# A change to a kernel

A Trainium2 kernel in raw Bass. Each change is traced through the code before it is run; then its result is given, and at the end why.

## The inputs

The reference program's inputs, by name, type and shape:

~~~text
x: float32 [1250, 512]
src: int32 [20000]
dst: int32 [20000]
edge_attr_8: float32 [20000, 8]
edge_type_2: int32 [20000]
edge_weight: float32 [20000]
L0_gnn_weight: float32 [512, 512]
L0_gnn_bias: float32 [512]
L1_gnn_basis1: float32 [30, 512, 512]
L1_gnn_att1: float32 [2, 30]
L1_gnn_gate_w1: float32 [2, 512, 1]
L1_gnn_root1: float32 [512, 512]
L1_gnn_bias1: float32 [512]
L1_gnn_basis2: float32 [30, 512, 512]
L1_gnn_att2: float32 [2, 30]
L1_gnn_gate_w2: float32 [2, 512, 1]
L1_gnn_root2: float32 [512, 512]
L1_gnn_bias2: float32 [512]
L2_gnn_W: float32 [512, 512]
L2_gnn_b: float32 [512]
L3_gnn_Wq: float32 [512, 512]
L3_gnn_bq: float32 [512]
L3_gnn_Wk: float32 [512, 512]
L3_gnn_bk: float32 [512]
L3_gnn_Wv: float32 [512, 512]
L3_gnn_bv: float32 [512]
L3_gnn_Wo: float32 [512, 512]
L3_gnn_bo: float32 [512]
~~~

## The kernel

This version passes the check below. Parts that the changes do not touch are left out, as marked.

~~~python
from contextlib import ExitStack
import concourse.bass as bass
from concourse import mybir
F32 = mybir.dt.float32
F16 = mybir.dt.float16
BF16 = mybir.dt.bfloat16
I32 = mybir.dt.int32
ALU = mybir.AluOpType
ACT = mybir.ActivationFunctionType
AX = mybir.AxisListType
P = 128
NODES = 1250
NT = -(-NODES // P)
NN = NT * P
# ... lines 15 to 18 left out
CH = EDGES // EC
HALF = CH // 2
HEADS = 8
DK = D // HEADS
# ... lines 23 to 32 left out
FIXED = 4
MORE = 2
BIG = 1e30
QUADS = 2
RB = 256
NRB = NN // RB
STEPS = QUADS * NRB * NT
# ... lines 40 to 43 left out
BC = 8
# ... lines 45 to 55 left out
def gnn_resnorm(nc, a, out):
    ctx = ExitStack()
    with ctx:
        def sb(name, shape, dt):
            return ctx.enter_context(nc.sbuf_tensor(name, shape, dt))
        def sem(name):
            return ctx.enter_context(nc.semaphore(name))
        def dram(name, shape, dt):
            return nc.dram_tensor(name, shape, dt, kind="Internal").ap()
        bias_d = dram("bias_d", (DUMP + GC * P, HEADS), F32)
# ... lines 66 to 69 left out
        max_d = dram("max_d", (QUADS, NT * 4, P), F16)
# ... lines 71 to 86 left out
        qkb = sb("qkb", [DK, 2, HEADS], F32)
        w_b = W[:, :, :, :].rearrange("p a b c -> p (a b c)")
        r1 = R1[:, :]
        r1f = R1[:, :].bitcast(F32)
        r2 = R2[:, :]
        r3 = R3[:, :]
        CT = R1[:, :].rearrange("p (r k n) -> p r k n", r=2, k=NT)
        A16 = r2.bitcast(F16).rearrange("p (q k n) -> p q k n", q=2, k=NT)
# ... lines 95 to 111 left out
        key = r3[:, NT * D + 2 * NN:NT * D + 2 * NN + CH]
        o = 0
        def tmp(n):
# ... lines 115 to 117 left out
            return r1f[:, o - n:o]
# ... lines 119 to 149 left out
        SUPS = r1f[:, NT * NN - NT * D:NT * NN].bitcast(F16).rearrange("p (q k f) -> p q k f", q=2, k=NT)
        wst_first = r1f[:, NT * NN // 2 - 4 * D:NT * NN // 2].bitcast(F16).rearrange(
# ... lines 152 to 155 left out
        eq = r2[:, o:o + CH * CW // 2].bitcast(F16).rearrange("p (c w) -> p c w", c=CH)
        o += CH * CW // 2
        valA = r2[:, o:o + CH * MA // 2].bitcast(F16).rearrange("p (c m) -> p c m", m=MA)
        o += CH * MA // 2
        brow = r2[:, o:o + 2 * D].rearrange("p (a n) -> p a n", a=2)
# ... lines 161 to 169 left out
        BASIS_FIRST = [four(r2, NT * NN - (4 - n) * 4 * D) for n in range(4)]
        BASIS_1 = [four(w_b, 0), four(w_b, 4 * D), four(r3, NT * D), four(r3, NT * D + 4 * D)]
        BASIS_2 = [four(r2, 8 * D), four(r2, 12 * D)]
        wst_1 = staged(w_b, 8 * D)
        wst_2 = staged(r2, 16 * D)
# ... lines 175 to 178 left out
        def whole(at):
            return r2[:, at:at + FT * D].rearrange("p (f n) -> p f n", f=FT)
# ... lines 181 to 183 left out
        HT = r2[:, o:o + D]
        o += D
        bhl = r2[:, o:o + BC * HEADS].bitcast(F16).rearrange("p (c m) -> p c m", c=BC)
        o += BC * HEADS
        bramp = r2[:, o:o + GC * EC // 2].bitcast(F16)
        BM = r2[:, 0:GC * BC * EC // 2].bitcast(F16).rearrange("p (c e) -> p c e", c=BC)
        BMW = r2[:, GC * BC * EC // 2:GC * BC * EC].bitcast(F16).rearrange("p (c e) -> p c e", c=BC)
        BK = r2[:, FT * D:FT * D + 2 * BC * EC].rearrange("p (s n) -> p s n", s=2)
        o = FT * D
        def tmp2(n):
# ... lines 194 to 196 left out
            return r2[:, o - n:o]
# ... lines 198 to 204 left out
        o = 2 * HEADS * NN // 2 + NN // 2 + RB
        def kept(n):
# ... lines 207 to 209 left out
            return r2[:, o - n:o]
        attr = kept(CH * HEADS).rearrange("p (c h) -> p c h", h=HEADS)
        idx = kept(CH).bitcast(I32)
        bkey = kept(CH)
        bmax = kept(HEADS)
        bmax1 = kept(1)
        diag8 = kept(HEADS)
        first = kept(BC)
# ... lines 218 to 229 left out
        def halves(region, slot, n):
            return region[0:n, slot * HEADS * NN // 2:(slot + 1) * HEADS * NN // 2].bitcast(F16).rearrange(
                "p (h n) -> p h n", h=HEADS)
        QHH = halves(r2, 0, P)
        QL = halves(r2, 1, DK + 1)
        KHD = halves(r2, 1, P)[DK:P]
        KHL = halves(r3, 0, P)
        KH = halves(r3, 1, DK + 1)
        half = NT * NN // 2
        VA = r1f[:, 0:NT * D].rearrange("p (k h e) -> p k h e", k=NT, h=HEADS)
        o1 = NT * D
        mx = r1f[:, o1:o1 + NT * HEADS].rearrange("p (q k h) -> p q k h", q=QUADS, k=NT)
        mxk = r1f[:, o1 + 80:o1 + 160].rearrange("p (q m) -> p q m", q=QUADS)
        mxT = r1f[:, o1 + 160:o1 + 160 + P].bitcast(F16).rearrange("p (q n) -> p q n", q=QUADS)
        o1 += 160 + P
        mvs = r1f[:, o1:o1 + 2 * NT].rearrange("p (k u) -> p k u", u=2)
        rstds = r1f[:, o1 + 2 * NT:o1 + 3 * NT]
        o1 += 3 * NT
        rden = r1f[:, o1:o1 + QUADS * RB].rearrange("p (q r) -> p q r", q=QUADS)
        assert o1 + QUADS * RB <= half
        nmask = r1f[:, half:2 * half].bitcast(BF16).rearrange("p (i n) -> p i n", i=NT)
        o2 = HEADS * NN
        junk = r2[:, o2:o2 + NN // 2].bitcast(F16)
        negative = r2[0:DK, o2 + NN // 2 + P:o2 + NN // 2 + P + DK // 2].bitcast(F16)
# ... lines 254 to 260 stand in the diff
        PS = ctx.enter_context(nc.psum_tensor("PS", [P, 8, 512], F32))
        def mm_out(b, n, m=P):
            return PS[0:m, b, 0:n]
        edges_in = sem("edges_in")
        brow_zero = sem("brow_zero")
        const = sem("const")
        vs = sem("vs")
        ext_t = sem("ext_t")
        tab_out = sem("tab_out")
        tab_in = sem("tab_in")
        ready = sem("ready")
        b16_made = sem("b16_made")
        zero_made = sem("zero_made")
        zero_out = sem("zero_out")
        own_made = sem("own_made")
        hot_made = sem("hot_made")
        more_made = sem("more_made")
        more_used = sem("more_used")
# ... lines 279 to 354 left out
        qkl_made = sem("qkl_made")
        qk_copied = sem("qk_copied")
        k_copied = sem("k_copied")
        v_done = sem("v_done")
        v_made = sem("v_made")
        mt_done = sem("mt_done")
        nmask_made = sem("nmask_made")
        s_done = sem("s_done")
        s_used = sem("s_used")
        mxk_made = sem("mxk_made")
        mxt_done = sem("mxt_done")
        mx_made = sem("mx_made")
        mx_out = [sem(f"mx_out{q}") for q in range(QUADS)]
        mrow_in = [sem(f"mrow_in{q}") for q in range(QUADS)]
        kone_made = sem("kone_made")
        wo_in = sem("wo_in")
        bias_rd = [sem(f"bias_rd{i}") for i in range(NB)]
        st_done = sem("st_done")
# ... lines 373 to 378 stand in the diff
        y_made = sem("y_made")
        p_done = sem("p_done")
        r_made = sem("r_made")
        stats_made = sem("stats_made")
        std4_made = sem("std4_made")
        out_sem = sem("out_sem")
        block = ctx.enter_context(nc.Block())
        def within(v, least, most):
            return nc.s_assert_within(v, least, most,
                                      skip_runtime_bounds_check_because="made on the chip from chunk numbers")
        def tile_ranges(eng, t4):
            ap = tab[:, bass.ds(t4 * 4, 4)]
            _, vals = nc.values_load_multi_w_load_instructions(ap, engines=(eng.engine,), min_val=0,
                                                                max_val=2 ** 31 - 1)
            ranges = []
            for p in vals:
                first = within((p >> 8) & 255, 0, CH - FIXED - 1)
                end = within(first + (p & 255) + FIXED, FIXED + 1, CH)
                ranges.append((first, end, eng.snap(p >> 16)))
# ... lines 398 to 415 left out
                return [("v", FT + t // 3, t % 3)]
            return []
        def finished(o_, t):
            return [(kind, g) for kind, g, n in portions(o_, t) if n == 2]
        def lessened(o_, t):
            return [6 * (o_ + 1) + n for n, at in enumerate((4, 7, 9, 12, 15, 17)) if at == t and o_ < FT - 1]
        turns = [("q", g) for g in range(6)] + [("v", 0)]
        turns += [w for o_ in range(FT) for t in range(2 * NT) for w in finished(o_, t)] + [("m", 1)]
        turn_bank = [6, 7, 4, 5] + [6 + s % 2 for s in range(4, len(turns))]
        def BANK_OF(kind, g):
            return turn_bank[turns.index((kind, g))]
        def TURNED(i):
            return PS[:, 2 * (i % 2):2 * (i % 2) + 2, :].rearrange("p a b -> p (a b)").bitcast(F16)
        def mixes_of(i):
            return range(min(M0 + 3 * i, MIXES), min(M0 + 3 * i + 3, MIXES))
        def MIXED(m):
            return 2 if m % 2 == 0 else 5 if m < M0 else 0 if m < MIXES else 1
        def bias_at(n):
# ... lines 434 to 439 stand in the diff
        def _(sp):
            sp.dma_start(dcm_i[0:HALF, :, :], a["dst_c"].rearrange("(g c) e -> c g e", g=2)).then_inc(ends_in, 16)
            sp.dma_start(src_i, a["src_t"]).then_inc(edges_in, 16)
            sp.dma_start(dst_i, a["dst_t"]).then_inc(edges_in, 16)
            sp.dma_start(typ_i, a["type_t"]).then_inc(edges_in, 16)
            sp.dma_start(wgt, a["weight_t"]).then_inc(edges_in, 16)
            for i in range(2):
                sp.dma_start(gw[:, i, :, :], a[f"gate_w{i + 1}_t"].rearrange("p (t r) -> p t r", r=RELS)).then_inc(
                    small_in, 16)
            sp.dma_start(qkb[:, 0, :], a["bq_t"]).then_inc(small_in, 16)
            sp.dma_start(qkb[:, 1, :], a["bk_t"]).then_inc(small_in, 16)
            sp.wait_ge(brow_zero, 1)
            for n, name in enumerate(BIASES):
                sp.dma_start(brow[32 * (n % 4):32 * (n % 4) + 2, n // 4, :],
                             a[name].rearrange("(u n) -> u n", u=1).broadcast_to([2, D])).then_inc(small_in, 16)
            def load_basis(m):
                layer, s = divmod(m, MIXES)
                landed = basis2_in[m % 2] if layer else basis_in[m % 4]
# ... lines 458 to 555 left out
            def load_bias(t):
                rb, j = divmod(t, NT)
                n = HEADS * width(rb)
                sp.dma_start(BR[t % NB][:, 0:n], bias_d[0:DUMP, :].rearrange("(c r) h -> c (r h)", r=NN)[
                    j * P:(j + 1) * P, 2 * rb * BW:2 * rb * BW + n]).then_inc(bias_rd[t % NB], 16)
# ... lines 561 to 570 left out
            sp.wait_ge(s_used, NT * HEADS)
            load_bias(2)
            for t in range(NB, NRB * NT):
                sp.wait_ge(p_made, max(n + 1 for n in range(STEPS) if ORDER[n][0] == t - NB))
# ... lines 575 to 581 left out
        def _(pool):
# ... lines 583 to 622 left out
                pool.wait_ge(o_done, 4 + k)
                for n in range(ZE + ZB + 2 * k, ZE + ZB + 2 * k + 2):
                    zeros(n)
            pool.wait_ge(o_done, NT)
            pool.wait_ge(w_in[0], 16 * 4)
            for n in range(ZE + ZB + 8, ZF):
                zeros(n)
            pool.iota(bramp, [[-1, GC * EC]], base=GC * EC, channel_multiplier=0,
                      allow_small_or_imprecise_dtypes=True).then_inc(bramp_made, 1)
            pool.wait_ge(zero_out, 16 * ZF)
            for b in range(BATCHES):
                if b == BATCHES - 1:
                    pool.wait_ge(loops_out, NT)
                    pool.memset(KH[DK:DK + 1, :, :], MSCALE).then_inc(kone_made, 1)
                pool.wait_ge(bsl_made, b + 1)
                for c in range(b * BC, (b + 1) * BC):
                    if c and c % GC == 0:
                        pool.wait_ge(scattered, 16 * c)
# ... lines 641 to 646 stand in the diff
        def _(dve):
            V = nc.vector
            chain = [0]
            def step(ins):
                chain[0] += 1
                ins.then_inc(vs, 1)
                dve.wait_ge(vs, chain[0])
            dve.sem_inc(more_made, CH)
            dve.wait_ge(const, CONST)
            V.tensor_scalar(minus16, ident16[:, :], -1.0, None, ALU.mult).then_inc(minus_made, 1)
            V.memset(fix16[:, 0:96], 0.0)
            V.tensor_tensor(fix16[:, 96:128], ident16[:, 64:96], ident16[:, 96:128], ALU.subtract).then_inc(fix_made, 1)
            step(V.tensor_scalar(jpi[:, 1:2], jpi[:, 0:1], FT - 1, None, ALU.bitwise_and))
            step(V.tensor_copy(jp[:, 0:1], jpi[:, 1:2]))
            V.tensor_scalar(jmask, iota16[:, 0:FT], jp[:, 0:1], None, ALU.is_equal).then_inc(jmask_made, 1)
            V.memset(PS[:, 2, :], 0.0)
            V.memset(PS[:, 5, :], 0.0).then_inc(ps_zero, 1)
            dve.wait_ge(ends_in, 16)
# ... lines 665 to 672 left out
            step(V.tensor_scalar(bound[0:TT, 1:2], pidx[0:TT, :], float(CW), float(CW - 1), ALU.mult, ALU.add))
            step(V.tensor_scalar(ramp[0:TT, :], iota16[0:TT, 0:CH], -1.0, float(CH), ALU.mult, ALU.add))
# ... lines 675 to 681 left out
            step(V.tensor_scalar(lohi[0:TT, 0:1], lohi[0:TT, 0:1], -1.0, float(CH), ALU.mult, ALU.add))
            step(V.tensor_scalar(lohi[0:TT, 0:1], lohi[0:TT, 0:1], float(CH - FIXED - 1), None, ALU.min))
            step(V.tensor_scalar(ramp[0:TT, :], iota16[0:TT, 0:CH], 1.0, None, ALU.add))
            step(V.tensor_tensor(val[0:TT, :], cond[0:TT, :], ramp[0:TT, :], ALU.mult))
            step(V.tensor_reduce(lohi[0:TT, 1:2], val[0:TT, :], AX.X, ALU.max))
            step(V.scalar_tensor_tensor(lohi[0:TT, 1:2], lohi[0:TT, 0:1], float(FIXED + 1), lohi[0:TT, 1:2], ALU.add, ALU.max))
            V.scalar_tensor_tensor(visits[0:TT, :], lohi[0:TT, 1:2], -float(FIXED), lohi[0:TT, 0:1], ALU.add,
# ... lines 689 to 694 left out
            step(V.scalar_tensor_tensor(part_col[0:EC, :], parts[0:EC, :], -float(CW), part_col[0:EC, :], ALU.mult,
                                        ALU.add))
            for test, by in ((ALU.is_lt, -1.0), (ALU.is_ge, 1.0)):
                edge = 0.0 if by < 0 else float(CW)
                step(V.tensor_scalar(over[0:EC, :], part_col[0:EC, :], edge, by, test, ALU.mult))
                step(V.tensor_tensor(parts[0:EC, :], parts[0:EC, :], over[0:EC, :], ALU.add))
                step(V.scalar_tensor_tensor(part_col[0:EC, :], over[0:EC, :], -float(CW), part_col[0:EC, :], ALU.mult,
                                            ALU.add))
            step(V.scalar_tensor_tensor(key[0:EC, :], parts[0:EC, :], float(NN), rowf[0:EC, :], ALU.mult, ALU.add))
# ... lines 704 to 708 left out
            step(V.tensor_tensor(bound[0:TT, 0:1], PS[0:TT, 3, 0:1], lohi[0:TT, 1:2], ALU.subtract))
            step(V.tensor_scalar(bound[0:TT, 0:1], bound[0:TT, 0:1], float(CH), None, ALU.add))
# ... lines 711 to 730 left out
            V.memset(PS[:, 2, NODES - 2 * D:NN - 2 * D], 0.0)
            V.memset(PS[:, 5, NODES - 2 * D:NN - 2 * D], 0.0).then_inc(pad_zero, 1)
            dve.wait_ge(tab_in, 16)
            def make(rng, t4, j):
                lo, hi, off = rng
                def fixed(m):
                    V.tensor_scalar(hot[0:EC, FIXED * (j % 2) + m, 0:NODES], iota16[0:EC, 0:NODES], base[0:EC, bass.ds(t4, 1), j],
                                    key[0:EC, bass.ds(lo + m, 1)], ALU.add, ALU.is_equal).then_inc(hot_made, 1)
                dve.wait_ge(built, t4 * 4 + (j + 1))
                fixed(0)
                with dve.Fori(lo + FIXED, hi) as c:
                    v = c + off
                    dve.wait_ge(more_used, v + 1)
                    V.tensor_scalar(flat(more[0:EC, bass.ds(v & (MORE - 1), 1), 0:NODES]), iota16[0:EC, 0:NODES],
                                    base[0:EC, bass.ds(t4, 1), j], key[0:EC, bass.ds(c, 1)], ALU.add,
# ... lines 746 to 757 left out
            step(V.tensor_reduce(lowrow, ident[:, :].rearrange("p (g u) -> p g u", u=32)[:, :, 1], AX.X, ALU.add))
            step(V.tensor_scalar(lowrow, lowrow, -1.0, None, ALU.mult))
            step(V.tensor_copy(b16[:, :, :], brow))
            V.scalar_tensor_tensor(b16[:, :, :], b16[:, :, :], lowrow, brow, ALU.mult, ALU.add).then_inc(b16_made, 1)
            with dve.Fori(1, NT) as t4:
                windows(t4)
            def turned_low(n, i):
                dve.wait_ge(xth_made, (n - 1) * NT + i + 1)
                V.tensor_tensor(XT16[:, 1, :, i * P:(i + 1) * P],
                                PS[:, 6 + i % 2, :].rearrange("p (a b) -> p a b", a=FT),
# ... lines 768 to 777 left out
            def norm(s, i):
# ... lines 779 to 781 left out
                if s == 3:
                    V.scalar_tensor_tensor(x, z, dis[:, i:i + 1], x, ALU.mult, ALU.add).then_inc(o_used, 1)
                else:
                    V.tensor_tensor(x, z, x, ALU.add).then_inc(o_used, 1)
# ... lines 786 to 810 left out
            for k in range(1, NT):
                z_low(1, k)
                if k == 2:
# ... lines 814 to 816 left out
                    V.scalar_tensor_tensor(bdf[0:HALF, :, :], bdf[0:HALF, :, :], float(NN), bsf[0:HALF, :, :],
                                           ALU.mult, ALU.add).then_inc(keyc_made, 1)
                    V.tensor_copy(bkey[0:EC, :], bdst_t[0:EC, :])
                    step(V.tensor_copy(btf[0:EC, :], bsrc_t[0:EC, :]))
                    V.scalar_tensor_tensor(bkey[0:EC, :], bkey[0:EC, :], float(NN), btf[0:EC, :],
                                           ALU.mult, ALU.add).then_inc(bkey_made, 1)
                if k == 3:
                    V.tensor_reduce(bmax[0:EC, :], attr[0:EC, :, :].rearrange("p c h -> p h c"), AX.X,
                                    ALU.max).then_inc(bmax_made, 1)
                    for e in range(GC):
                        V.tensor_scalar(own_ramp[:, e:e + 1], pidx, -1.0, float((GC - e) * EC), ALU.mult, ALU.add)
                    for e in range(GC):
                        ins = V.tensor_scalar(own_dump[:, e:e + 1], pidx, float(DUMP + e * P), None, ALU.add)
# ... lines 830 to 832 left out
                if k == 5:
                    split_low(0)
                    dve.wait_ge(bmt_done, 1)
                    step(V.tensor_reduce(bmax1[0:HEADS, :], mm_out(7, EC, HEADS), AX.X, ALU.max))
                    V.tensor_scalar(diag8[0:HEADS, :], ident[0:HEADS, 0:HEADS], bmax1[0:HEADS, :], None,
                                    ALU.mult).then_inc(bdiag_made, 1)
                if k == 7:
                    dve.wait_ge(bmb_done, 1)
                    V.tensor_tensor(attr[0:EC, :, :], attr[0:EC, :, :],
                                    PS[0:EC, 6, 0:HEADS].rearrange("p (u h) -> p u h", u=1).broadcast_to(
                                        [EC, CH, HEADS]), ALU.subtract).then_inc(bdiff_made, 1)
            def matched(b, lows=()):
# ... lines 845 to 863 left out
                step(V.tensor_reduce(first[0:EC, :], BMW[0:EC, :, :], AX.X, ALU.max))
                low()
                step(V.tensor_scalar(bhl[0:EC, :, 0:HEADS], attr[0:EC, cs, :], BSCALE, None, ALU.mult))
                V.scalar_tensor_tensor(bhl[0:EC, :, HEADS:], attr[0:EC, cs, :], BSCALE, bhl[0:EC, :, 0:HEADS],
                                       ALU.mult, ALU.subtract).then_inc(bhl_made, 1)
                V.tensor_tensor(notrep[0:EC, :].rearrange("p (g i) -> p g i", i=GC),
                                first[0:EC, :].rearrange("p (g i) -> p g i", i=GC),
# ... lines 871 to 877 left out
                step(V.tensor_tensor(idx[0:EC, cs], moved[0:EC, :], bkey[0:EC, cs], ALU.add))
                low()
            def summed_low(b):
                cs = slice(b * BC, (b + 1) * BC)
                dve.wait_ge(bsh_made, b + 1)
                V.tensor_tensor(attr[0:EC, cs, :],
                                PS[0:EC, 0, 0:16 * BC].rearrange("p (c m) -> p c m", c=BC)[:, :, HEADS:],
                                attr[0:EC, cs, :], ALU.add).then_inc(bsl_made, 1)
# ... lines 886 to 898 left out
            def summed_counts(i):
                dve.wait_ge(o_done, 2 * NT + i + 1)
                cols = slice(i * P, (i + 1) * P)
                step(V.tensor_tensor(CT[:, 0, :, cols], CT[:, 0, :, cols], CT[:, 1, :, cols], ALU.add))
                blk = CT[:, 0, i, cols]
                V.tensor_tensor(blk, blk, ident16[:, :], ALU.add).then_inc(csum_made, 1)
# ... lines 905 to 914 left out
            V.tensor_copy(degs, PS[:, 3, 32:32 + NT]).then_inc(deg_copied, 1)
# ... lines 916 to 940 left out
            def row_max(idx):
# ... lines 942 to 944 left out
                V.tensor_tensor_reduce(out=junk[:, 0:NODES],
                                       in0=PS[:, b0:b0 + 3, :].rearrange("p a b -> p (a b)")[:, 0:NODES],
                                       in1=nmask[:, i, 0:NODES], scale=1.0, scalar=-3e38, op0=ALU.add, op1=ALU.max,
# ... lines 948 to 952 left out
            def max_turned(q):
                dve.wait_ge(mxt_done, q + 1)
                V.tensor_scalar(mxT[0:NT * 4, q, :], mm_out(BANK_OF("m", q), P, NT * 4), -1.0 / MSCALE, None, ALU.mult).then_inc(
                    mx_made, 1)
            for i in range(NT):
                neighbours(i)
            dve.wait_ge(nmask_made, NT)
            for o_ in range(FT):
                for t in range(2 * NT):
                    if o_ == 2 and t == 0:
                        max_kept(0)
                    row_max(o_ * 2 * NT + t)
                    if o_ == FT - 1 and t == 1:
                        max_turned(0)
            max_kept(1)
            max_turned(1)
            def weigh(n):
                t, q = ORDER[n]
# ... lines 971 to 982 stand in the diff
                V.tensor_scalar(rden[:, :, 0:w], PS[:, 6, :].rearrange("p (q r) -> p q r", q=QUADS)[:, :, 0:w], 1e-30,
                                None, ALU.max).then_inc(den_read, 1)
            def inverted(rb, q, half):
                lo, hi = half * RB // 2, min((half + 1) * RB // 2, width(rb))
                dve.wait_ge(den_read, rb + 1)
                V.reciprocal(rden[:, q, lo:hi], rden[:, q, lo:hi]).then_inc(rden_made, 1)
            def divided(rb, q):
                n = rb * QUADS + q
                dve.wait_ge(rden_made, 2 * (n + 1))
                w = width(rb)
                y = yT[:, 2 * q:2 * q + 2, rb * RB:rb * RB + w]
                dve.wait_ge(y_read, n + 1)
                V.tensor_tensor(y, y, rden[:, q, 0:w].rearrange("p (u r) -> p u r", u=1).broadcast_to([P, 2, w]),
                                ALU.mult).then_inc(y_made, 1)
            def residual(i):
                dve.wait_ge(p_done, i + 1)
                V.tensor_tensor(X[:, i, :], mm_out(7, D), X[:, i, :], ALU.add).then_inc(r_made, 1)
                dve.wait_ge(r_made, i + 1)
                step(V.bn_stats(bns, X[:, i, :]))
                V.bn_aggr(mvs[:, i, :], bns).then_inc(stats_made, 1)
            def normalised(k, lo, hi):
                dve.wait_ge(std4_made, k + 1)
                step(V.reciprocal(rstds[:, lo:hi], rstds[:, lo:hi]))
                for i in range(lo, hi):
                    V.tensor_scalar(X[:, i, :], X[:, i, :], mvs[:, i, 0:1], rstds[:, i:i + 1], ALU.subtract,
                                    ALU.mult).then_inc(x_made, 1)
# ... lines 1009 to 1023 stand in the diff
                    inverted(NRB - 1, q, half)
                divided(NRB - 1, q)
            normalised(0, 0, 2 * (NRB - 1))
            for i in range(2 * (NRB - 1), NT):
                residual(i)
            normalised(1, 2 * (NRB - 1), NT)
        @block.scalar
        def _(act):
            S = nc.scalar
            for i in range(2):
                act.dma_start(attin[0:BJ, RELS * i:RELS * (i + 1)], a[f"att{i + 1}_r"]).then_inc(att_in, 16)
            for i in range(2):
                lo, hi = i * NT // 2, (i + 1) * NT // 2
                act.dma_start(XTP[:, lo:hi, :, :].rearrange("p k f n -> p (k f n)"),
                              a["xt"][:, lo * D:hi * D]).then_inc(xtp_in[i], 16)
                if i == 0:
                    act.dma_start(W0P.rearrange("p f n -> p (f n)"), a["W0"]).then_inc(w0_in, 16)
# ... lines 1041 to 1047 left out
            for i in range(2 * RELS):
                ins = S.activation(attbd[0:BJ, i // RELS, i % RELS, :], jmask[0:BJ, :], ACT.Copy,
# ... lines 1050 to 1058 left out
            def first_high(i):
                act.wait_ge(sup_done, i + 1)
                S.activation(SUPS[:, 0, i, :], mm_out(6 + i % 2, D), ACT.Copy).then_inc(suph_made, 1)
            def first_low(i):
                act.wait_ge(sup_less, i + 1)
                S.activation(SUPS[:, 1, i, :], mm_out(6 + i % 2, D), ACT.Copy).then_inc(sup_made, 1)
            def first_mix_high(m):
# ... lines 1066 to 1068 left out
                S.activation(WST(m)[:, m % 2, 0, :], mm_out(MIXED(m), D), ACT.Copy).then_inc(wh_made, 1)
            def first_mix_low(m):
                act.wait_ge(w_less, m + 1)
                S.activation(WST(m)[:, m % 2, 1, :], mm_out(MIXED(m), D), ACT.Copy).then_inc(wl_made, 1)
# ... lines 1073 to 1087 left out
            with act.Fori(0, NT) as t4:
                for j in range(4):
                    act.wait_ge(built, t4 * 4 + (j + 3))
                    act.wait_ge(stored[j], t4 * 48 + 48)
                    banks = PS[:, 3 * (j % 2):3 * (j % 2) + 3, :].rearrange("p a b -> p (a b)")
                    S.activation(stage16[:, j, :], banks[:, 0:NN], ACT.Copy).then_inc(copied, 1)
                    act.wait_ge(fixed_up, t4 * 4 + (j + 1))
                    S.activation(flat(A16[32 * j:32 * j + 32, 1, bass.ds(t4, 1), :]), banks[96:128, 0:NN],
# ... lines 1096 to 1099 left out
            def transposed(n, i):
                act.wait_ge(xt_done, (n - 1) * NT + i + 1)
                S.activation(XT16[:, 0, :, i * P:(i + 1) * P],
                             PS[:, 6 + i % 2, :].rearrange("p (a b) -> p a b", a=FT), ACT.Copy).then_inc(xth_made, 1)
            def mixed_high(m):
# ... lines 1105 to 1108 left out
                S.activation(WST(m)[:, h, 0, :], mm_out(MIXED(m), D), ACT.Copy).then_inc(wh_made, 1)
                if h == 0 and m % MIXES and m != M0:
                    mix_stored(g - 1)
            def split_high(n):
# ... lines 1113 to 1122 left out
                S.activation(W16[:, slot, 0, :, :], src, ACT.Copy).then_inc(w16h_made, 1)
            def deviation(s, i):
                act.wait_ge(var_made, NORMS[s] * NT + i + 1)
                S.activation(std, mv[:, 1:2], ACT.Sqrt, bias=eps).then_inc(std_made, 1)
            def gates_opened(layer, lo, hi):
# ... lines 1128 to 1130 left out
                S.activation(gate[:, lo:hi, :].rearrange("p a b -> p (a b)"), PS[:, 3, RELS * lo:RELS * hi],
                             ACT.Sigmoid).then_inc(gate_made, 1)
                act.wait_ge(gate_made, 2 * layer + 1 + (lo > 0))
            def z_high(s, k):
                for r in range(ZRELS[s]):
# ... lines 1136 to 1138 left out
                    S.activation(Z[:, r, 0, k, :], mm_out(zi % 2, D), ACT.Copy, scale=scale).then_inc(zh_made, 1)
# ... lines 1140 to 1153 left out
            for k in range(2, NT):
# ... lines 1155 to 1157 left out
                if k == 7:
                    act.wait_ge(bdiff_made, 1)
                    S.activation(attr[0:EC, :, :], attr[0:EC, :, :], ACT.Exp).then_inc(bexp_made, 1)
            def hidden(i):
# ... lines 1162 to 1164 left out
                S.activation(HT, mm_out(4 + i % 2, D), ACT.Relu).then_inc(h_made, 1)
            def summed_high(b):
                act.wait_ge(bsum_done, b + 1)
                S.activation(attr[0:EC, b * BC:(b + 1) * BC, :],
                             PS[0:EC, 0, 0:16 * BC].rearrange("p (c m) -> p c m", c=BC)[:, :, 0:HEADS],
# ... lines 1170 to 1198 left out
            S.activation(dis, degs, ACT.Sqrt).then_inc(dis_sqrt, 1)
# ... lines 1200 to 1214 left out
            def high_part(g):
# ... lines 1216 to 1218 left out
                for e in range(2):
                    h = 2 * o_ + e
                    ins = S.activation((QHH, KHL)[which][0:DK, h, lo:hi],
                                       PS[DK * e:DK * (e + 1), BANK_OF("q", g), 0:hi - lo],
                                       ACT.Identity, bias=qkb[:, which, h:h + 1])
                ins.then_inc(qkh_made, 1)
            def low_part(g):
# ... lines 1226 to 1228 left out
                for e in range(2):
                    h = 2 * o_ + e
                    low = KHL[DK:P, h, lo:hi] if which else QL[0:DK, h, lo:hi]
                    ins = S.activation(low, PS[DK * e:DK * (e + 1), BANK_OF("q", g), 0:hi - lo], ACT.Identity,
                                       bias=qkb[:, which, h:h + 1])
                ins.then_inc(qkl_made, 1)
            def value(i):
                act.wait_ge(v_done, i + 1)
                S.activation(VA[:, i, :, :].rearrange("p h e -> p (h e)"), mm_out(BANK_OF("v", i), D),
# ... lines 1238 to 1243 left out
            value(0)
            for o_ in range(FT):
                for t in range(2 * NT):
                    for g in lessened(o_, t):
                        low_part(g)
                    for kind, g in finished(o_, t):
                        if kind == "q":
                            high_part(g)
                        elif kind == "v":
                            value(g)
            act.wait_ge(s_used, NT * HEADS)
            def y_kept(rb, q):
                n = rb * QUADS + q
                act.wait_ge(pv_done, QUADS * NT * rb + QUADS * (NT - 1) + q + 1)
                w = width(rb)
                S.activation(yT[:, 2 * q:2 * q + 2, rb * RB:rb * RB + w],
                             PS[:, 4 + q, :].rearrange("p (e r) -> p e r", e=2)[:, :, 0:w], ACT.Copy).then_inc(y_read, 1)
# ... lines 1261 to 1270 stand in the diff
                    y_kept(rb - 1, m)
            for q in range(QUADS):
                y_kept(NRB - 1, q)
            def deviations(k, lo, hi):
                act.wait_ge(stats_made, hi)
                S.activation(rstds[:, lo:hi], mvs[:, lo:hi, 1], ACT.Sqrt, bias=eps).then_inc(std4_made, 1)
            deviations(0, 0, 2 * (NRB - 1))
            deviations(1, 2 * (NRB - 1), NT)
        @block.tensor
        def _(pe):
            T = nc.tensor
            pe.wait_ge(const, CONST)
            pe.wait_ge(ready, 1)
            T.matmul(mm_out(0, 4 * HALF, TT), ones[0:HALF, 0:TT], diag4[0:HALF, :, :].rearrange("p a b -> p (a b)"),
                     start=True, stop=True).then_inc(ext_t, 1)
            def mix(m):
                layer = m // MIXES
# ... lines 1288 to 1293 left out
                for c in range(4):
                    ins = T.matmul(PS[32 * c:32 * c + RELS * FT, MIXED(m), :],
                                   attbd[0:BJ, layer, :, :].rearrange("p r j -> p (r j)"),
                                   BASIS(m)[0:BJ, c, :], start=True, stop=True, skip_group_check=True)
                ins.then_inc(w_done, 1)
            def first_mix_less(m):
                pe.wait_ge(wh_made, m + 1)
                T.matmul(mm_out(MIXED(m), D), minus16[:, :], WST(m)[:, m % 2, 0, :], start=False, stop=True,
                         skip_group_check=True).then_inc(w_less, 1)
            def first_support(i):
# ... lines 1304 to 1307 left out
                for f in range(FT):
                    ins = T.matmul(mm_out(6 + i % 2, D), XTP[:, i, f, :], W0P[:, f, :], start=f == 0, stop=f == FT - 1)
                ins.then_inc(sup_done, 1)
            def first_less(i):
                pe.wait_ge(suph_made, i + 1)
                T.matmul(mm_out(6 + i % 2, D), minus16[:, :], SUPS[:, 0, i, :], start=False, stop=True,
                         skip_group_check=True).then_inc(sup_less, 1)
            pe.wait_ge(w0_in, 16)
            pe.wait_ge(minus_made, 1)
            for i in range(NT + 1):
                if i < NT:
                    first_support(i)
                if i == 1:
                    pe.wait_ge(ready, 2)
                    T.matmul(mm_out(3, 1, TT), upper[0:TT, :], visits[0:TT, :], start=True, stop=True).then_inc(ext_t, 1)
# ... lines 1323 to 1336 left out
            def fix(t4, j):
                pe.wait_ge(copied, t4 * 4 + (j + 1))
                for b, (p0, p1) in enumerate(REAL):
                    ins = T.matmul(mm_out(3 * (j % 2) + b, p1 - p0), fix16[:, :], stage16[:, j, p0:p1], start=False,
                                   stop=True, skip_group_check=True)
                ins.then_inc(fixed_up, 1)
            def build(rng, j, t4, first):
                lo, hi, off = rng
                def visit(c, hots, first):
                    for b, (p0, p1) in enumerate(REAL):
                        ins = T.matmul(mm_out(3 * (j % 2) + b, p1 - p0),
                                       own[0:EC, bass.ds(c, 1), :, :].rearrange("p c m w -> p (c m w)"),
                                       hots(p0, p1), start=first, stop=True, skip_group_check=True)
# ... lines 1350 to 1362 left out
                elif not first:
# ... lines 1364 to 1375 left out
            def turn(n, i):
# ... lines 1377 to 1382 left out
                for f in range(FT):
                    src = HT[:, f * P:(f + 1) * P] if n == 2 else X[:, i, f * P:(f + 1) * P]
                    ins = T.transpose(PS[:, 6 + i % 2, f * P:(f + 1) * P], src, ident[:, :])
                ins.then_inc(xt_done, 1)
            def gates(layer, i):
# ... lines 1388 to 1392 left out
                for n, (p, q) in enumerate(THREE):
                    for f in range(FT):
                        ins = T.matmul(PS[:, 3, RELS * i:RELS * (i + 1)], XT16[:, p, f, i * P:(i + 1) * P],
                                       gw16[:, q, layer, f, :], start=n == 0 and f == 0, stop=n == 2 and f == FT - 1)
                ins.then_inc(gate_done, 1)
            def z_tile(s, k):
                pe.wait_ge(xt_made, (s - 1) * NT + k + 1)
                for r in range(ZRELS[s]):
# ... lines 1401 to 1405 left out
                    if s == 3:
                        bias, one = bias_at(3)
                        terms.append((one, bias))
                    for n, (lhs, rhs) in enumerate(terms):
                        ins = T.matmul(mm_out(zi % 2, D), lhs, rhs, start=n == 0, stop=n == len(terms) - 1)
                    ins.then_inc(zz_done, 1)
            def out_tile(s, i, mixes=()):
# ... lines 1413 to 1419 left out
                bias, one = bias_at(s)
                if s == 0:
                    terms = [(A16[:, p, k, rows], SUP[:, q, k, :]) for p, q in THREE for k in range(NT)]
                    terms.append((one, bias))
                elif s == 3:
                    terms = [(CT[:, 0, k, rows], Z[:, 0, q, k, :]) for k in range(NT) for q in range(2)]
                else:
                    terms = [(XT16[:, p, f, rows], W16[:, 2, q, f, :]) for p, q in THREE for f in range(FT)]
                    terms.append((one, bias))
# ... lines 1429 to 1431 left out
                for n, (lhs, rhs) in enumerate(terms):
                    ins = T.matmul(mm_out(4 + i % 2, D), lhs, rhs, start=n == 0, stop=n == len(terms) - 1)
# ... lines 1434 to 1456 left out
            for k in range(2, NT):
                z_tile(1, k)
                if k == 4:
                    pe.wait_ge(bmax_made, 1)
                    T.transpose(mm_out(7, EC, HEADS), bmax[0:EC, :], ident[0:EC, 0:EC]).then_inc(bmt_done, 1)
                if k == 6:
                    pe.wait_ge(bdiag_made, 1)
                    T.matmul(mm_out(6, HEADS, EC), ones[0:HEADS, 0:EC], diag8[0:HEADS, :], start=True,
                             stop=True).then_inc(bmb_done, 1)
            def summed(b):
# ... lines 1467 to 1469 left out
                for c in range(BC):
                    for i in range(GC):
                        ins = T.matmul(PS[0:EC, 0, 16 * c:16 * c + 16],
# ... lines 1473 to 1495 left out
            def degrees(i):
                pe.wait_ge(csum_made, i + 1)
                for k in range(NT):
                    ins = T.matmul(PS[:, 3, 32 + i:33 + i], CT[:, 0, k, i * P:(i + 1) * P], ones16[:, 0:1],
# ... lines 1500 to 1531 left out
            def turn_free(kind, g):
                s = turns.index((kind, g))
                held = [r for r in range(s) if turn_bank[r] == turn_bank[s]]
                if held:
                    last, n = turns[held[-1]]
                    if last == "q":
                        pe.wait_ge(qkl_made, n + 1)
                    elif last == "v":
# ... lines 1540 to 1542 left out
            def queries_keys(g, n):
# ... lines 1544 to 1548 left out
                for f in range(FT):
                    ins = T.matmul(mm_out(BANK_OF("q", g), hi - lo), W16[:, 1 + which, q, f, o_ * P:(o_ + 1) * P],
# ... lines 1551 to 1556 left out
            def less_high(g):
# ... lines 1558 to 1560 left out
                for e in range(2):
                    ins = T.matmul(PS[DK * e:DK * (e + 1), BANK_OF("q", g), 0:hi - lo], negative,
                                   (QHH, KHL)[which][0:DK, 2 * o_ + e, lo:hi], start=False, stop=True,
                                   skip_group_check=True)
                ins.then_inc(ql_done, 1)
            def values(i, n):
# ... lines 1567 to 1570 left out
                for f in range(FT):
                    T.matmul(mm_out(bank, D), XT16[:, p, f, i * P:(i + 1) * P], W16[:, 0, q, f, :],
                             start=n == 0 and f == 0, stop=False)
                if n == 2:
                    bias, one = bias_at(4)
                    T.matmul(mm_out(bank, D), one, bias, start=False, stop=True).then_inc(v_done, 1)
            def neighbours(i):
                if i >= 2:
                    pe.wait_ge(nmask_made, i - 1)
                for k in range(NT):
                    ins = T.transpose(TURNED(i)[:, k * P:(k + 1) * P], CT[:, 0, k, i * P:(i + 1) * P], ident16[:, :])
                ins.then_inc(mt_done, 1)
            def max_scores(idx):
# ... lines 1584 to 1589 left out
                for b, (lo, hi) in enumerate(REAL):
                    queries, keys = lower if (idx + b) % 2 else upper
                    ins = T.matmul(mm_out(3 * (idx % 2) + b, hi - lo), queries, keys[:, lo:hi], start=True, stop=True)
                ins.then_inc(s_done, 1)
            def max_turned(q):
                turn_free("m", q)
                pe.wait_ge(mxk_made, q + 1)
                T.transpose(mm_out(BANK_OF("m", q), P, NT * 4), mxk[:, q, :], ident[:, :]).then_inc(mxt_done, 1)
# ... lines 1598 to 1603 left out
            for g in range(6):
                less_high(g)
                neighbours(g + 2)
                if g in (0, 2, 3):
                    queries_keys_whole(3 + (0, 2, 3).index(g))
# ... lines 1609 to 1628 left out
            def scores(n):
                t, q = ORDER[n]
# ... lines 1631 to 1633 left out
                if n in (0, NB):
                    pe.wait_ge(mrow_in[q], 16)
                if n < 2:
                    pe.wait_ge(s_used, NT * HEADS - 1 + n)
                w = width(rb)
                cols = slice(rb * RB, rb * RB + w)
                for i in range(4):
                    h = 4 * q + i
                    for k, (key, query) in enumerate(((KHL, QHH), (KH, QL))):
                        ins = T.matmul(PS[:, 2 * (n % 2) + i // 2, (i % 2) * RB:(i % 2) * RB + w],
                                       key[:, h, j * P:(j + 1) * P], query[:, h, cols], start=k == 0, stop=k == 1)
                ins.then_inc(st_done, 1)
            def weighted(n):
                t, q = ORDER[n]
                rb, j = divmod(t, NT)
                w = width(rb)
                pe.wait_ge(p_made, n + 1)
                if j == 0 and rb:
# ... lines 1652 to 1667 stand in the diff
                    pe.wait_ge(r_made, i)
                for t in range(FT):
                    T.matmul(mm_out(7, D), yT[:, t, i * P:(i + 1) * P], Wo[:, t, :], start=t == 0, stop=False)
                bias, one = bias_at(5)
                T.matmul(mm_out(7, D), one, bias, start=False, stop=True).then_inc(p_done, 1)
            pe.wait_ge(kone_made, 1)
            pe.wait_ge(k_copied, 16 * FT)
            pe.wait_ge(qkl_made, 6 * FT)
            scores(0)
            max_turned(1)
            scores(1)
            pe.wait_ge(v_made, NT)
            pe.wait_ge(mx_made, 2)
            for n in range(STEPS):
# ... lines 1682 to 1692 stand in the diff
    import numpy as np
    import concourse.bacc as bacc
    from concourse.bass_utils import run_bass_kernel_spmd
    nc = bacc.Bacc("TRN2", target_bir_lowering=False, num_devices=1)
    i = {k: np.asarray(v) for k, v in inputs.items()}
    def tiles(w):
        return w.reshape(FT, P, D).transpose(1, 0, 2).reshape(P, FT * D)
    def rows(v):
        return np.concatenate([v, np.zeros((P - v.shape[0],) + v.shape[1:], v.dtype)])
    nodes = np.concatenate([i["x"], np.zeros((NN - NODES, D), i["x"].dtype)]).reshape(NT, P, D)
    laid = {
        "x": nodes.transpose(1, 0, 2).reshape(P, NT * D),
        "xt": nodes.reshape(NT, P, FT, P).transpose(3, 0, 2, 1).reshape(P, NT * D),
        "src_t": rows(i["src"].reshape(CH, EC).T),
        "dst_t": rows(i["dst"].reshape(CH, EC).T),
        "dst_c": i["dst"].reshape(CH, EC),
        "src_c": i["src"].reshape(CH, EC),
        "type_t": rows(i["edge_type_2"].reshape(CH, EC).T),
        "weight_t": rows(i["edge_weight"].reshape(CH, EC).T),
        "attr_t": rows(i["edge_attr_8"].reshape(CH, EC, HEADS).transpose(1, 0, 2)),
        "W0": tiles(i["L0_gnn_weight"]),
        "b0": i["L0_gnn_bias"],
        "W2": tiles(i["L2_gnn_W"].T),
        "b2": i["L2_gnn_b"],
        "bq_t": i["L3_gnn_bq"].reshape(HEADS, DK).T,
        "bk_t": i["L3_gnn_bk"].reshape(HEADS, DK).T,
# ... lines 1719 to 1724 left out
    for n in (1, 2):
        basis = i[f"L1_gnn_basis{n}"].reshape(BASES, FT, MIXES, 4, D).transpose(0, 1, 2, 3, 4).reshape(BJ, MIXES, 4 * D)
        laid[f"basis{n}_s"] = rows(basis).transpose(1, 0, 2)
        laid[f"att{n}_r"] = np.repeat(i[f"L1_gnn_att{n}"].T, FT, axis=0)
# ... lines 1729 to 1739 left out
~~~

## The check

Each version is built for the chip and then run in the instruction-level simulator with its race detector on. The run must end, and the outputs must be finite and agree with the reference within bounds. A version can fail by a data race, a semaphore race, a deadlock, NaN or inf, wrong values, a read of memory that it has not written, or a refusal by the build. The simulator fills memory that was never written with NaN and refuses most reads of bytes that still belong to an earlier tile. The race detector takes semaphore waits and drains, with what follows from them, as order. Queue order serves between TensorE's matmuls and transposes, except in the row-tile case below; on another engine it does not order a compute instruction's write after an earlier compute instruction's read, whatever the distance. It also counts as data races, when nothing orders them, two engines on one PSUM bank and 32-partition quadrant, reads included; two matmuls from different row tiles of one tiling mode into one bank and quadrant; and two Pool instructions in which different Q7 cores both read or both write the same 16 partitions, the cores being counted from each operand's start partition. A wait on an engine's compute instruction covers its earlier compute instructions. Most reads of SBUF or PSUM bytes last written under another tensor's name are refused, padding included.

## Change 1, to the kernel above

~~~diff
--- before.py
+++ after.py
@@ -254,7 +254,9 @@
         yT = XT
         BW = 4 * RB
         BR = [w_b[:, 0:2 * BW], w_b[:, 2 * BW:4 * BW], r1f[:, half:half + 2 * BW]]
-        ER = r1f[:, half + 2 * BW:half + 6 * BW].rearrange("p (s n) -> p s n", s=4)
+        ERS = [r1f[:, half + (2 + n) * BW:half + (3 + n) * BW] for n in range(4)]
+        ERS += [r2[:, HEADS * NN + n * BW:HEADS * NN + (n + 1) * BW] for n in range(2)]
+        NE = len(ERS)
         assert 6 * BW <= half
         NB = len(BR)
         Wo = W[:, 2, :, :]
@@ -373,6 +375,8 @@
         e_made = sem("e_made")
         p_made = sem("p_made")
         pv_done = sem("pv_done")
+        summed_up = [sem(f"summed_up{q}") for q in range(QUADS)]
+        den_done = sem("den_done")
         den_read = sem("den_read")
         rden_made = sem("rden_made")
         y_read = sem("y_read")
@@ -434,6 +438,13 @@
             return b16[32 * (n % 4):32 * (n % 4) + 2, n // 4, :], ones16[32 * (n % 4):32 * (n % 4) + 2, :]
         ORDER = [(t, q) for q in range(QUADS) for t in range(NB)]
         ORDER += [(t, q) for t in range(NB, NRB * NT) for q in range(QUADS)]
+        PAIRS = sorted(((ORDER.index((rb * NT + 2 * p, q)), ORDER.index((rb * NT + 2 * p + 1, q)))
+                        for rb in range(NRB) for p in range(NT // 2) for q in range(QUADS)
+                        if (rb, p) != (NRB - 1, NT // 2 - 1)), key=lambda pair: pair[1])
+        def pair_added(k):
+            q = ORDER[PAIRS[k][0]][1]
+            return summed_up[q], 16 * sum(ORDER[n][1] == q for n, last in PAIRS[0:k + 1])
+        SINGLE = [n for n in range(STEPS) if not any(n in pair for pair in PAIRS)]
         def width(rb):
             return min(RB, NODES - rb * RB)
         @block.sync
@@ -641,6 +652,10 @@
                     pool.indirect_dma_start(bias_d, bass.IndirectOffsetOnAxis(ap=idx[:, c:c + 1], axis=0),
                                             attr[:, c, :], None, bounds_check=DUMP + GC * P - 1, oob_is_err=True,
                                             compute_op=ALU.add).then_inc(scattered, 16)
+            for n, last in PAIRS:
+                pool.wait_ge(p_made, last + 1)
+                pool.wait_ge(pv_done, n + 1)
+                pool.dma_start(ERS[n % NE], ERS[last % NE], accum_op=ALU.add).then_inc(summed_up[ORDER[n][1]], 16)
         CONST = 12
         SMALL_LOADS = 4 + len(BIASES)
         @block.vector
@@ -971,12 +986,15 @@
                 dve.wait_ge(e_made, n + 1)
                 dve.wait_ge(bias_rd[t % NB], 16 * (t // NB + 1))
                 w = width(t // NT)
-                p = ER[:, n % 4, :].rearrange("p (h r) -> p h r", h=4)[:, :, 0:w]
+                p = ERS[n % NE].rearrange("p (h r) -> p h r", h=4)[:, :, 0:w]
                 V.scalar_tensor_tensor(p, p, BIG,
                                        BR[t % NB].rearrange("p (r h) -> p h r", h=HEADS)[:, 4 * q:4 * q + 4, 0:w],
                                        ALU.min, ALU.mult).then_inc(p_made, 1)
             def denominators(rb):
-                dve.wait_ge(pv_done, QUADS * NT * (rb + 1))
+                if rb < NRB - 1:
+                    dve.wait_ge(den_done, QUADS * NT // 2 * (rb + 1))
+                else:
+                    dve.wait_ge(pv_done, STEPS)
                 if rb:
                     dve.wait_ge(y_made, QUADS * rb)
                 w = width(rb)
@@ -1009,15 +1027,15 @@
             for n in range(STEPS):
                 rb, m = divmod(n, QUADS * NT)
                 weigh(n)
-                if rb and m == 0:
+                if rb and m == 3:
                     denominators(rb - 1)
-                if rb and m in (1, 2, 4, 5):
+                if rb and m in (4, 5, 7, 8):
                     half = (m - 1) % 3
-                    inverted(rb - 1, m // 4, half)
-                if rb and m in (3, 6):
-                    divided(rb - 1, m // 6)
-                if rb and m in (9, 15):
-                    residual(2 * (rb - 1) + (m == 15))
+                    inverted(rb - 1, m // 7, half)
+                if rb and m in (6, 9):
+                    divided(rb - 1, m // 9)
+                if rb and m in (13, 19):
+                    residual(2 * (rb - 1) + (m == 19))
             denominators(NRB - 1)
             for q in range(QUADS):
                 for half in range(2):
@@ -1261,10 +1279,15 @@
             for n in range(STEPS):
                 rb, m = divmod(n, QUADS * NT)
                 act.wait_ge(st_done, n + 1)
-                if n >= 4:
-                    act.wait_ge(pv_done, n - 3)
+                if n >= NE:
+                    act.wait_ge(pv_done, n - NE + 1)
+                    for k, (one, last) in enumerate(PAIRS):
+                        if one == n - NE:
+                            act.wait_ge(den_done, k + 1)
+                        if last == n - NE:
+                            act.wait_ge(*pair_added(k))
                 w = width(rb)
-                S.activation(ER[:, n % 4, :].rearrange("p (h r) -> p h r", h=4)[:, :, 0:w],
+                S.activation(ERS[n % NE].rearrange("p (h r) -> p h r", h=4)[:, :, 0:w],
                              PS[:, 2 * (n % 2):2 * (n % 2) + 2, :].rearrange("p a (e r) -> p (a e) r", e=2)[:, :, 0:w],
                              ACT.Exp, scale=DK ** -0.5).then_inc(e_made, 1)
                 if rb and m in (0, 1):
@@ -1652,16 +1675,26 @@
                     pe.wait_ge(y_read, QUADS * (rb - 1) + q + 1)
                 for e in range(2):
                     for i in range(4):
-                        T.matmul(PS[32 * i:32 * i + 32, 4 + q, e * RB:e * RB + w],
-                                 VA[:, j, 4 * q + i, 32 * e:32 * e + 32], ER[:, n % 4, i * RB:i * RB + w],
+                        ins = T.matmul(PS[32 * i:32 * i + 32, 4 + q, e * RB:e * RB + w],
+                                 VA[:, j, 4 * q + i, 32 * e:32 * e + 32], ERS[n % NE][:, i * RB:i * RB + w],
                                  start=j == 0 and e == 0, stop=j == NT - 1, skip_group_check=True)
-                if j == 0 and rb:
-                    pe.wait_ge(den_read, rb)
+                if n in SINGLE:
+                    ins = denominator(n, False, j == NT - 1)
+                ins.then_inc(pv_done, 1)
+            def denominator(n, first, last):
+                t, q = ORDER[n]
+                w = width(t // NT)
                 for i in range(4):
                     ins = T.matmul(PS[32 * i:32 * i + 32, 6, q * RB:q * RB + w], ones[:, 0:32],
-                                   ER[:, n % 4, i * RB:i * RB + w],
-                                   start=j == 0 and q == 0, stop=j == NT - 1, skip_group_check=True)
-                ins.then_inc(pv_done, 1)
+                                   ERS[n % NE][:, i * RB:i * RB + w], start=first, stop=last, skip_group_check=True)
+                return ins
+            def paired(k):
+                n, last = PAIRS[k]
+                (t, q), rb = ORDER[n], ORDER[n][0] // NT
+                pe.wait_ge(*pair_added(k))
+                if t % NT == 0 and rb:
+                    pe.wait_ge(den_read, rb)
+                denominator(n, t % NT == 0 and q == 0, t % NT == NT - 2).then_inc(den_done, 1)
             def projected(i):
                 pe.wait_ge(y_made, QUADS * (i // 2 + 1))
                 if i:
@@ -1682,11 +1715,14 @@
                 rb, m = divmod(n, QUADS * NT)
                 if n + 2 < STEPS:
                     scores(n + 2)
+                for k, (one, last) in enumerate(PAIRS):
+                    if last == n - 2:
+                        paired(k)
                 weighted(n)
                 if n == QUADS * NT:
                     pe.wait_ge(wo_in, 16)
-                if rb and m in (8, 14):
-                    projected(2 * (rb - 1) + (m == 14))
+                if rb and m in (11, 17):
+                    projected(2 * (rb - 1) + (m == 17))
             for i in range(2 * (NRB - 1), NT):
                 projected(i)
 def kernel(**inputs):
~~~

### Trace

1. Hunks, in the diff's order.
- `ER` (four slots in R1) becomes `ERS`: four slots in r1f and two in r2, so NE = 6.
- Semaphores `summed_up0/1` and `den_done` are added.
- `PAIRS`, `pair_added` and `SINGLE` are tables made in Python.
- Pool gains one accumulating SBUF-to-SBUF DMA per pair.
- `weigh` uses `ERS[n % NE]`, and `denominators` waits on `den_done` except for the last block.
- DVE moves `denominators`, `inverted`, `divided` and `residual` to later steps.
- The ACT exp waits on `pv_done`, `den_done` and `summed_up`.
- PE splits the denominator matmuls (bank 6) out of `weighted` into `paired`, called in loop `n` for the pair with `last == n - 2`.
- `projected` moves to m = 11 and 17.

2. Numbers. NT = 10, NN = 1280, RB = 256, NRB = 5, STEPS = 100, BW = 1024 and NB = 3. ORDER is 0:(0,0), 1:(1,0), 2:(2,0), 3:(0,1), 4:(1,1), 5:(2,1), 6:(3,0), 7:(3,1), 8:(4,0), 9:(4,1), 10:(5,0), and n = 2t + q from there on. PAIRS sorted by last member is k0 (0,1), k1 (3,4), k2 (2,6), k3 (5,7), k4 (8,10), k5 (9,11), k6 (12,14) and so on. The last block lacks its final two, so there are 48 pairs and SINGLE is 96 to 99.

3. Space of the slots. In r1f, `half` = 6400 and the four slots end at 6400 + 6144 = 12544, as before. In r2, the new slots are columns 10240 to 12288. A16 covers NT * NN = 12800 fp32 columns of r2, so they fit. QHH and QL end at 10240. Who else owns those bytes? `junk` (10240 to 10880) is written by `row_max` on DVE, `negative` (11008 to 11040) is read by PE, and `attr` starts at 11136 and feeds the scatter. The ACT stream has `act.wait_ge(s_used, NT * HEADS)` before its exps, and exp 4 also waits for `st_done` 5, an increment of a later PE instruction than every reader of `negative`. Columns 10880 to 11008 may have an owner in left-out lines. The scatter must be complete before the bias loads, whose waits are also left out. These points stay open but show no fault.

4. Operand legality of the Pool DMA. Both sides are SBUF fp32 with 128 partitions and no cast. The Trainium skill's DMA page ties accumulation during DMA to the GpSimd queue, which is where this is issued. Source and destination slots differ: k0 uses 1 to 0, k2 uses 0 to 2, k4 uses slot 4 to slot 2. In block 4 the exp writes only 226 of each 256 columns, while the DMA moves all 1024. The other 30 were written at full width by earlier steps, so they are initialised, and no matmul reads them.

5. Is the DMA ordered against both slots' users? `pool.wait_ge(p_made, last + 1)` covers both DVE writes. `pool.wait_ge(pv_done, n + 1)` covers PE's value read of the destination. The source is only read, so a simultaneous PE value read of it is harmless. Before reuse, ACT waits `pv_done` and, for `last`, `pair_added(k)`. For `one` it waits `den_done` k + 1, which follows the PE wait on `pair_added(k)`.

6. Can two DMAs on one `summed_up` semaphore be in flight together? For q = 0, k0 then k2: k2 needs `p_made` 7, hence exp 6, which waits `den_done` 1, which follows `summed_up0` at 16. For k4 then k6: exp 14 waits the denominator of k4, whose `one` is 8. For q = 1, k3 then k5: exp 11 waits `den_done` 4. The previous DMA has always landed, so one increment stream does not mix with another.

7. Does PE reach each `paired` before something it already waits on? Loop n issues `scores(n + 2)`, then `paired` for `last == n - 2`, then `weighted(n)`.
- Loop 3: scores(5), paired(0), weighted(3). Exp 6 needs `den_done` 1, and is not needed until scores(8) in loop 6. Fine.
- Loop 6: scores(8), then paired(1), since last = 4. Exp 9 needs `den_done` 2 and is not needed before scores(11) in loop 9. Fine.
- k2 has its members only four apart in last and first: first 2, last 6. `paired(2)` runs in loop 8, after `scores(10)`.

8. ACT at n = 8: `n - NE` = 2, and 2 is the `one` of k2, so `act.wait_ge(den_done, 3)` is emitted ahead of exp 8. Only `paired(2)` brings the count to 3, since pairs 0 and 1 give 2. Now `scores(10)` writes `PS[:, 2 * (n % 2) + i // 2, ...]`, banks 0 and 1. Exp 8 reads `PS[:, 2 * (n % 2):2 * (n % 2) + 2, ...]`, the same banks 0 and 1. So scores(10) must follow exp 8. The three lines at the head of `scores` that would hold that wait are left out.

9. Could the order come from elsewhere in the passing code? Before scores(10) in loop 8, PE has run weighted(7), with `p_made` 8, hence only exp 7. Nothing printed there covers exp 8, and `weighted(8)` comes after. A passing version therefore needs a wait in `scores` equivalent to `e_made` of at least 9. The change does not touch those lines.

10. The cycle: PE stands in scores(10) for exp 8; ACT stands before exp 8 for `den_done` 3; `den_done` 3 comes from `paired(2)`, behind scores(10) in PE's stream. Pool's DMA for k2 can finish, needing only `p_made` 7 and `pv_done` 3, but that does not help. DVE waits in weigh(8) for `e_made` 9. No other engine increments `den_done`.

11. Is a later pair also caught? Regular pairs such as (8,10): exp 14 needs k4, run in loop 12, and scores(16) is in loop 14. No cycle. The pair (5,7): exp 11 needs k3, run in loop 9, before scores(13) in loop 11. Only (2,6), made by the irregular start of ORDER, has `last + 2 == one + NE`.

12. The rest, briefly. Bank 6 is started by the q = 0 pair with j = 0, and q = 1 goes on in other columns with `start` false. The first pair of later blocks waits `den_read`. For rb = 0, `den_done` 10 is the count of that block's pairs. DVE's `denominators(0)` after weigh(23) needs k9, last = 19, run in loop 21: that comes before weighted(23), so it closes.

13. Weighing: races and semaphore mixing were not found in the printed code, and space and operands close. The wait cycle at step 8 holds on every schedule, provided the bank-reuse wait that the unchanged code needs is in the unseen lines. Were it absent, the banks would race instead. The forecast is a hang in the attention loop, with PE at scores(10) and ACT before exp 8.

Verdict before the run: it deadlocks (chance of passing: 5 in 100).

### Result

The version failed with a semaphore race.

~~~text
SemaphoreRace: PE (I-11339) waits for semaphore $233 summed_up1 >= 16, which can be met by Pool (I-1243) (incremented it to 16) and also by Pool (I-1249) (incremented it to 32): on hardware the wait may pass after either.
~~~

## Trying a fix

PE's wait is `paired(1)`'s: pair (3,4), q = 1, makes `summed_up1` 16. Pool's next q = 1 DMA, pair (5,7), makes it 32. That DMA waits only for `p_made` 8 and `pv_done` 6. Exp 7 waits for pair 0 alone, and `pv_done` 6 precedes `paired(1)` in loop 6, so nothing orders the second increment after the first or after the wait. Step 6 compared k3 with k5 and passed over k1 and k3. Pool must wait for the preceding DMA of the same semaphore; `PAIRS` alternates q, so that is pair k - 2. This guards PE's and ACT's waits alike. Behind it stands the cycle of steps 8 to 10: exp 8 needs `paired(2)`, placed behind `scores(10)`, which likely needs exp 8. `paired` must come first.

~~~diff
--- before.py
+++ after.py
@@ -653,5 +653,7 @@
                                             attr[:, c, :], None, bounds_check=DUMP + GC * P - 1, oob_is_err=True,
                                             compute_op=ALU.add).then_inc(scattered, 16)
-            for n, last in PAIRS:
+            for k, (n, last) in enumerate(PAIRS):
+                if k >= QUADS:
+                    pool.wait_ge(*pair_added(k - QUADS))
                 pool.wait_ge(p_made, last + 1)
                 pool.wait_ge(pv_done, n + 1)
@@ -1714,9 +1716,9 @@
             for n in range(STEPS):
                 rb, m = divmod(n, QUADS * NT)
-                if n + 2 < STEPS:
-                    scores(n + 2)
                 for k, (one, last) in enumerate(PAIRS):
                     if last == n - 2:
                         paired(k)
+                if n + 2 < STEPS:
+                    scores(n + 2)
                 weighted(n)
                 if n == QUADS * NT:
~~~

Each later increment of a `summed_up` semaphore now follows the landing that the earlier waits count. `paired(k)` in loop last + 2 needs only scores already issued, and its `den_read` needs weigh 20 * rb + 3, whose scores were issued in loop 20 * rb + 1, so no new cycle appears. Counts and space are unchanged. The remaining risk is an owner of r2 columns 10240 to 12288 in left-out lines, or another race that the first message hid. Chance of passing: 77 in 100.

The patched version passed the check.

The pass bears out that the added order removes the race, a cure as far as the check goes; the patched version was not run on a chip. Only the DMA of pair 3 gains order, so its overlap with pair 1's is given up; a Pool wait for `den_done` 2 there would also do. Moving `paired` ahead of `scores(n + 2)` was not tested alone, and the cycle behind it rests on a guess at left-out lines. `scores` now queues behind each sum.

## Why change 1 failed

An increment that a wait did not count is safe if it is ordered after that wait or after the increments counted, and a shared semaphore gives neither by itself. Before the change no line waited on `summed_up`: the denominator matmuls followed PE's own `p_made` wait, with no DMA between.

A chip can be harmed. The Trainium skill's DMA page says two DMAs in flight on one semaphore can fill the count before the first has fully landed, so PE could read slot 3 partly summed.

The trace in hindsight. Step 6 went wrong. For q = 0 it began at the first two pairs, but for q = 1 it wrote "k3 then k5", and then stated that "The previous DMA has always landed". The numbers of steps 2 and 7 were enough to test the skipped pair. Step 13 repeated the false clearance and forecast a hang where the check reported a semaphore race.

The wait cycle of steps 8 to 10 is separate. No run shows it: the message reports only the race, whose wait in loop 6 comes earlier in PE's stream. It rests on a bank-reuse wait in omitted lines. The patched version cannot have it, because `paired(2)` now stands ahead of `scores(10)`. That is consistent with the cycle being real, but proves nothing.

To carry over. When several DMAs raise one semaphore to successive multiples of 16, check every adjacent pair on it whose earlier count a wait names, the irregular first ones above all: what the later DMA's issue is ordered after, earlier waits in its queue included, must imply that the earlier has landed or that the waits on its count have passed.
